# Causal masking of the attention scores shared between VectorE, ScalarE and GpSimd, with the mask events split by half

A Trainium2 kernel in raw Bass, reviewed for correctness before it was run.

## The reference

~~~python
import numpy as np
import jax
import jax.numpy as jnp
def _softmax(x, axis=-1):
    return jax.nn.softmax(x, axis=axis)
def _gelu(x):
    return jax.nn.gelu(x, approximate=True)
def _silu(x):
    return jax.nn.silu(x)
def _sigmoid(x):
    return jax.nn.sigmoid(x)
def _layernorm(x, axis=-1, eps=1e-05):
    m = jnp.mean(x, axis=axis, keepdims=True)
    v = jnp.var(x, axis=axis, keepdims=True)
    return (x - m) / jnp.sqrt(v + eps)
def _scatter_add(tgt, idx, src, axis=0):
    return tgt.at[idx].add(src)
def _segment_sum(src, seg, n):
    return jax.ops.segment_sum(src, seg, n)
kernel_name = 'mk_seq_preln_d1_jaxref_r4_aad26a'
def setup_inputs(seed: int=0):
    np.random.seed(seed)
    _w = jnp.asarray
    def _L0_attn_setup():
        import jax, jax.numpy as jnp
        import numpy as np
        N_HEADS = 16
        CHUNK = 128
        def _phi(x):
            return jax.nn.elu(x) + 1.0
        key = jax.random.key(seed)
        ks = jax.random.split(key, 5)
        d = 256
        scale = (2.0 / (d + d)) ** 0.5
        W = lambda k: jax.random.normal(k, (d, d), jnp.float32) * scale
        return {'x': jax.random.normal(ks[0], (4, 1024, d), jnp.float32), 'Wq': W(ks[1]), 'bq': jnp.zeros((d,), jnp.float32), 'Wk': W(ks[2]), 'bk': jnp.zeros((d,), jnp.float32), 'Wv': W(ks[3]), 'bv': jnp.zeros((d,), jnp.float32), 'Wo': W(ks[4]), 'bo': jnp.zeros((d,), jnp.float32)}
    _L0_attn_in = _L0_attn_setup()
    def _L0_ffn_setup():
        import jax, jax.numpy as jnp
        import numpy as np
        B, S, H, F, G = (8, 512, 256, 1024, 128)
        EPS = 1e-05
        def _dequant(q, scales, g):
            K, N = q.shape
            w = (q.astype(jnp.float32) - 128.0).reshape(K // g, g, N) * scales[:, None, :]
            return w.reshape(K, N)
        key = jax.random.key(seed)
        ks = jax.random.split(key, 8)
        x = jax.random.normal(ks[0], (B, S, H), dtype=jnp.float32)
        ln_gamma = jnp.ones((H,), jnp.float32)
        ln_beta = jnp.zeros((H,), jnp.float32)
        fc1_q = jax.random.randint(ks[1], (H, F), 0, 64, dtype=jnp.int32)
        fc2_q = jax.random.randint(ks[2], (F, H), 0, 64, dtype=jnp.int32)
        fc1_scales = jax.random.uniform(ks[3], (H // G, F), jnp.float32) * 0.02 + 0.001
        fc2_scales = jax.random.uniform(ks[4], (F // G, H), jnp.float32) * 0.02 + 0.001
        fc1_bias = jax.random.normal(ks[5], (F,), jnp.float32) * 0.02
        fc2_bias = jax.random.normal(ks[6], (H,), jnp.float32) * 0.02
        return {'x': x, 'ln_gamma': ln_gamma, 'ln_beta': ln_beta, 'fc1_q': fc1_q, 'fc1_scales': fc1_scales, 'fc1_bias': fc1_bias, 'fc2_q': fc2_q, 'fc2_scales': fc2_scales, 'fc2_bias': fc2_bias}
    _L0_ffn_in = _L0_ffn_setup()
    _d = {'L0_attn_x': _L0_attn_in['x'], 'L0_attn_Wq': _L0_attn_in['Wq'], 'L0_attn_bq': _L0_attn_in['bq'], 'L0_attn_Wk': _L0_attn_in['Wk'], 'L0_attn_bk': _L0_attn_in['bk'], 'L0_attn_Wv': _L0_attn_in['Wv'], 'L0_attn_bv': _L0_attn_in['bv'], 'L0_attn_Wo': _L0_attn_in['Wo'], 'L0_attn_bo': _L0_attn_in['bo'], 'L0_ffn_ln_gamma': _L0_ffn_in['ln_gamma'], 'L0_ffn_ln_beta': _L0_ffn_in['ln_beta'], 'L0_ffn_fc1_q': _L0_ffn_in['fc1_q'], 'L0_ffn_fc1_scales': _L0_ffn_in['fc1_scales'], 'L0_ffn_fc1_bias': _L0_ffn_in['fc1_bias'], 'L0_ffn_fc2_q': _L0_ffn_in['fc2_q'], 'L0_ffn_fc2_scales': _L0_ffn_in['fc2_scales'], 'L0_ffn_fc2_bias': _L0_ffn_in['fc2_bias']}
    _x0 = _d['L0_attn_x']
    _d['L0_attn_x'] = jax.random.normal(jax.random.fold_in(jax.random.key(seed), 1), (32, 512, 256), dtype=_x0.dtype)
    del _x0
    return _d
def reference(L0_attn_x, L0_attn_Wq, L0_attn_bq, L0_attn_Wk, L0_attn_bk, L0_attn_Wv, L0_attn_bv, L0_attn_Wo, L0_attn_bo, L0_ffn_ln_gamma, L0_ffn_ln_beta, L0_ffn_fc1_q, L0_ffn_fc1_scales, L0_ffn_fc1_bias, L0_ffn_fc2_q, L0_ffn_fc2_scales, L0_ffn_fc2_bias):
    def _L0_attn_ref(x, Wq, bq, Wk, bk, Wv, bv, Wo, bo):
        import jax, jax.numpy as jnp
        import numpy as np
        N_HEADS = 16
        CHUNK = 128
        def _phi(x):
            return jax.nn.elu(x) + 1.0
        b, s, dm = x.shape
        h = N_HEADS
        d = dm // h
        def proj(W, bias):
            y = x @ W.T + bias
            return y.reshape(b, s, h, d).transpose(0, 2, 1, 3).reshape(b * h, s, d)
        q = _phi(proj(Wq, bq))
        k = _phi(proj(Wk, bk))
        v = proj(Wv, bv)
        C = CHUNK
        n = s // C
        to_chunks = lambda t: t.reshape(b * h, n, C, d).transpose(1, 0, 2, 3)
        qc, kc, vc = (to_chunks(q), to_chunks(k), to_chunks(v))
        mask = jnp.tril(jnp.ones((C, C), bool))
        def step(carry, inp):
            S, z = carry
            qi, ki, vi = inp
            scores = jnp.einsum('bqd,bkd->bqk', qi, ki)
            scores = jnp.where(mask, scores, jnp.zeros((), scores.dtype))
            num = jnp.einsum('bqk,bkd->bqd', scores, vi) + jnp.einsum('bqd,bde->bqe', qi, S)
            kcum = jnp.cumsum(ki, axis=1) + z[:, None, :]
            den = jnp.sum(qi * kcum, axis=-1, keepdims=True)
            out = num / den
            S2 = S + jnp.einsum('bkd,bke->bde', ki, vi)
            z2 = z + ki.sum(axis=1)
            return ((S2, z2), out)
        init = (jnp.zeros((b * h, d, d), x.dtype), jnp.zeros((b * h, d), x.dtype))
        _, outs = jax.lax.scan(step, init, (qc, kc, vc))
        out = outs.transpose(1, 0, 2, 3).reshape(b, h, s, d).transpose(0, 2, 1, 3).reshape(b, s, dm)
        return out @ Wo.T + bo
    def _L0_ffn_ref(x, ln_gamma, ln_beta, fc1_q, fc1_scales, fc1_bias, fc2_q, fc2_scales, fc2_bias):
        import jax, jax.numpy as jnp
        import numpy as np
        B, S, H, F, G = (8, 512, 256, 1024, 128)
        EPS = 1e-05
        def _dequant(q, scales, g):
            K, N = q.shape
            w = (q.astype(jnp.float32) - 128.0).reshape(K // g, g, N) * scales[:, None, :]
            return w.reshape(K, N)
        residual = x
        mu = jnp.mean(x, axis=-1, keepdims=True)
        var = jnp.mean(jnp.square(x - mu), axis=-1, keepdims=True)
        h = (x - mu) * jax.lax.rsqrt(var + EPS) * ln_gamma + ln_beta
        hf = h.reshape(-1, H)
        w1 = _dequant(fc1_q, fc1_scales, G)
        y = hf @ w1 + fc1_bias
        y = jax.nn.silu(y)
        w2 = _dequant(fc2_q, fc2_scales, G)
        z = y @ w2 + fc2_bias
        return residual + 0.5 * z.reshape(residual.shape)
    x = L0_attn_x
    x = x + _L0_attn_ref(_layernorm(x, axis=-1), L0_attn_Wq, L0_attn_bq, L0_attn_Wk, L0_attn_bk, L0_attn_Wv, L0_attn_bv, L0_attn_Wo, L0_attn_bo)
    x = x + _L0_ffn_ref(_layernorm(x, axis=-1), L0_ffn_ln_gamma, L0_ffn_ln_beta, L0_ffn_fc1_q, L0_ffn_fc1_scales, L0_ffn_fc1_bias, L0_ffn_fc2_q, L0_ffn_fc2_scales, L0_ffn_fc2_bias)
    return x
_drawn_inputs = setup_inputs
def setup_inputs(seed=0):
    import zlib
    import numpy as np
    out = dict(_drawn_inputs(seed))
    spreads = {'L0_attn_bq': (0.0, 0.8),
     'L0_attn_bk': (0.0, 0.8),
     'L0_attn_bv': (0.0, 0.1),
     'L0_attn_bo': (0.0, 0.1),
     'L0_ffn_ln_gamma': (1.0, 0.2),
     'L0_ffn_ln_beta': (0.0, 0.1)}
    factors = {'L0_attn_Wq': 7.211, 'L0_attn_Wk': 3.922, 'L0_ffn_fc1_bias': 8.0, 'L0_ffn_fc2_bias': 8.0}
    for name, (base, spread) in spreads.items():
        noise = np.random.default_rng([zlib.crc32(name.encode()), seed]).standard_normal(out[name].shape)
        drawn = base * np.exp(spread * noise) if base else spread * noise
        out[name] = jnp.asarray(drawn.astype(out[name].dtype))
    for name, factor in factors.items():
        out[name] = (out[name] * factor).astype(out[name].dtype)
    return out
~~~

## The kernel before

This version passed the check below.

Parts that the change does not touch are left out, as marked.

~~~python
from contextlib import ExitStack
import concourse.bass as bass
from concourse import mybir
import numpy as np
F32 = mybir.dt.float32
F32R = mybir.dt.float32r
I32 = mybir.dt.int32
ALU = mybir.AluOpType
ACT = mybir.ActivationFunctionType
P = 128
EPS = 1e-5
class Event:
    def __init__(self, sem, per, step=1, early=0):
        self.sem, self.per, self.step, self.early = sem, per, step, early
    def done(self, instruction):
        return instruction.then_inc(self.sem, self.step)
    def value(self, batch, k):
        return (batch + self.early) * (self.per * self.step) + (k + 1) * self.step
class Waiter:
    def __init__(self, engine, i):
        self.engine, self.i, self.known = engine, i, {}
    def alone(self, event, shift=0, k=None):
        self.need(event, shift, k)
        self.engine.sem_inc(self.idle, 1)
    def need(self, event, shift=0, k=None):
        k = event.per - 1 if k is None else k
        if self.known.get((id(event), shift), -1) >= k:
# ... lines 28 to 32 left out
def build(nc, x, wq_t, bq, wk_t, bk, wv_t, bv, wo_t, bo, gamma, beta, q1, sc1, b1, q2, sc2, b2, out):
    B, S, D = x.shape
    F = q1.shape[1]
    HEADS = 16
    HD = D // HEADS
    C = S // P
    T = D // P
    HT = HEADS // T
    FT = F // P
    HALF = P // 2
    U = C * T
    HV = HT // 2
    G1, G2 = sc1.shape[0], sc2.shape[0]
    SLOTS = 4
# ... lines 47 to 49 left out
    with ExitStack() as ctx:
        def sb(name, shape, dtype=F32):
            return ctx.enter_context(nc.sbuf_tensor(name, shape, dtype))
        def bank(name):
            return ctx.enter_context(nc.psum_tensor(name, [P, 512], F32))
        def sem(name):
            return ctx.enter_context(nc.semaphore(name))
# ... lines 57 to 84 left out
        qk = sb("qk", [P, T, S])
        qh_hi, qh_lo = sb("qh_hi", [P, T, HV, S], F32R), sb("qh_lo", [P, T, HV, S], F32R)
        k_hi, k_lo = sb("k_hi", [P, T, S], F32R), sb("k_lo", [P, T, S], F32R)
        k_tok = sb("k_tok", [P, C, D])
        v_pad = sb("v_pad", [P, C, HT * T // 2, 4, HD])
        probs = [sb(f"probs{n}", [P, HT, P]) for n in range(2)]
        state = sb("state", [P, 2, T, P])
        gt_hi, gt_lo = sb("gt_hi", [P, T, S], F32R), sb("gt_lo", [P, T, S], F32R)
# ... lines 93 to 95 left out
        silu_f = sb("silu_f", [P, SLOTS, S])
        s_hi, s_lo = sb("s_hi", [P, FT, S], F32R), sb("s_lo", [P, FT, S], F32R)
        stats1, stats2 = sb("stats1", [P, C, 6]), sb("stats2", [P, C, 6])
        mv1, mv2 = sb("mv1", [P, C, 2]), sb("mv2", [P, C, 2])
        ve1, rstd1 = sb("ve1", [P, C]), sb("rstd1", [P, C])
        tiny = sb("tiny", [P, 6, C])
        stage_qkvo = {n: t for n, t in zip("qkvo", (phi_q, phi_k, k_tok, x1))}
        half_w2 = [P, FT // 2, D]
        def staged(ap, shape=None):
            ap = ap.rearrange("p a n -> p (a n)")
            return ap if shape is None else ap.rearrange("p (g n) -> p g n", n=shape[-1])
        w1_i = [staged(probs[t][:, :, :]) for t in range(T)]
        w2_i = [v_pad[:, 2 * n:2 * n + 2, :, :, :].rearrange("p c r a x -> p (c r a x)").rearrange("p (g n) -> p g n", n=D)
                for n in range(2)]
# ... lines 110 to 112 left out
        state_acc = bank("state_acc")
        sc = [bank(f"sc{r}") for r in range(2)]
        ring = [bank(f"ring{n}") for n in range(3)]
        USES = ["v1", "ht0", "ht1", "f1a", "f1b", "den0", "f2a", "f2b", "den1", "f3a", "f3b", "f4a", "f4b",
                "f5a", "f5b", "f6a", "f6b", "f7a", "f7b", "xt0", "xt1", "k0", "q0", "z0", "z1", "wo0", "wo1"]
        NEXT_USES = {"xt0", "xt1", "k0", "q0"}
        BORROWED = {"v0": state_acc, "kt0": sc[0], "kt1": sc[1], "f0a": num[0], "f0b": num[1]}
        FFN_USES = {"ht0", "ht1", "z0", "z1"} | {f"f{j}{ab}" for j in range(FT) for ab in "ab"}
        def qk_bank(is_q, m):
            return num[is_q] if m else ring_bank("kq"[is_q] + "0")
        def ring_bank(use):
            return BORROWED[use] if use in BORROWED else ring[USES.index(use) % 3]
        def ev(name, per, **more):
            return Event(sem(name), per, **more)
        load = ev("load", 1, step=16)
        ln1_st = ev("ln1_st", 1)
        ln1_mv = ev("ln1_mv", 1)
        ln1_ve = ev("ln1_ve", 1)
        ln1_r = ev("ln1_r", 1)
        xhat = ev("xhat", 1)
        e_xb = ev("e_xb", 1)
        xt_pe, xt_h, xt_l = ev("xt_pe", T), ev("xt_h", T), ev("xt_l", T)
        qk_pe, qk_exp, qk_clip, phi = ev("qk_pe", 2 * T), ev("qk_exp", 2 * T), ev("qk_clip", 2 * T), ev("phi", 2 * T)
        v_pe, v_sb = ev("v_pe", C // 2), ev("v_sb", C)
        kt_pe, kt_sb = ev("kt_pe", C // 2), ev("kt_sb", C // 2)
        kcum, qkcum = ev("kcum", T), ev("qkcum", T)
        e_kh, e_kl, e_qh, e_ql = ev("e_kh", T), ev("e_kl", T), ev("e_qh", T), ev("e_ql", T)
        sc_pe, masked = ev("sc_pe", U), ev("masked", 2 * U)
        upd_pe, snap = ev("upd_pe", C - 1), ev("snap", C - 1)
        av_pe = ev("av_pe", U)
        den_pe, den_sb, rden = ev("den_pe", T), ev("den_sb", T), ev("rden", U)
        attn, at_h, at_l = ev("attn", T), ev("at_h", T), ev("at_l", T)
        wo_pe, e_x1 = ev("wo_pe", C // 2), ev("e_x1", C // 2)
        ln2_v = ev("ln2_v", 7)
        ln2_p = ev("ln2_p", 2)
        e_hn2 = ev("e_hn2", 1)
        F_ = dict(early=1)
        e_hn, res_a, e_res = ev("e_hn", 1, **F_), ev("res_a", 1, **F_), ev("e_res", 1, **F_)
        ht_pe, ht_h, ht_l = ev("ht_pe", T, **F_), ev("ht_h", T, **F_), ev("ht_l", T, **F_)
        f_pe = ev("f_pe", T * FT, **F_)
        f_a, f_b = ev("f_a", FT, **F_), ev("f_b", FT, **F_)
        silu, sh, sl = ev("silu", FT, **F_), ev("sh", FT, **F_), ev("sl", FT, **F_)
        z_pe, e_out = ev("z_pe", C // 2, **F_), ev("e_out", C // 2, **F_)
        store = ev("store", 2, step=16, **F_)
        Waiter.idle = sem("idle")
        p_const, p_bias, p_dma = sem("p_const"), sem("p_bias"), sem("p_dma")
        p_wdma = {n: sem(f"p_wdma_{n}") for n in ("k", "q", "v", "o", "1", "2")}
        p_split_a, p_split_v, p_v, p_pe = sem("p_split_a"), sem("p_split_v"), sem("p_v"), sem("p_pe")
        LAST_READ = {
            "v1": (v_sb, 3), "ht0": (ht_l, 0), "ht1": (ht_l, 1), "den0": (den_sb, 0),
            "den1": (den_sb, 1), "z0": (e_out, 0), "z1": (e_out, 1), "wo0": (e_x1, 0), "wo1": (e_x1, 1),
            "xt0": (xt_l, 0), "xt1": (xt_l, 1), "k0": (phi, 0), "q0": (phi, 1),
        } | {f"f{j}{ab}": ((f_a, f_b)["ab".index(ab)], j) for j in range(FT) for ab in "ab"}
        def batch_shift(use):
            return -1 if use in FFN_USES else 1 if use in NEXT_USES else 0
        def free_bank(w, use, present):
            if use == "v0":
                w.need(snap, -1)
                return
            if use in ("kt0", "kt1"):
                w.need(masked, -1)
                return
            if use in ("f0a", "f0b"):
                w.need(*((phi, 0, 3) if "v1" in present else (attn, -1)))
                return
            n = USES.index(use)
            m = n - 1
            while True:
                earlier = m < 0
                other = USES[m % len(USES)]
                shift = batch_shift(other) - earlier
                exists = other in present or (earlier and not (isinstance(w.i, int) and w.i + shift >= B))
                if USES.index(other) % 3 == USES.index(use) % 3 and exists:
                    event, k = LAST_READ[other]
                    w.need(event, shift, k)
                    return
                m -= 1
        def pe_split3(e, target, pairs):
            n = 0
            for (lh, ll), (rh, rl) in pairs:
                for a, b in ((lh, rh), (lh, rl), (ll, rh)):
                    last = e.matmul(target, a, b, start=(n == 0), stop=(n == 3 * len(pairs) - 1))
                    n += 1
            return last
        def pe_projection(e, w, n, m, s, present):
            if m:
                w.need(attn, s - 1)
            else:
                free_bank(w, n + "0", present)
            cols = slice(m * P, (m + 1) * P)
            last = pe_split3(e, qk_bank("kq".index(n), m)[:, :], [
                ((w_hi[n][:, t, cols], w_lo[n][:, t, cols]), (xt_hi[:, t, :], xt_lo[:, t, :])) for t in range(T)])
            qk_pe.done(last)
        def pe_tokens(e, w, n, lhs, use, present, event):
            free_bank(w, use, present)
            for h in range(2):
                toks = slice((2 * int(use[-1]) + h) * P, (2 * int(use[-1]) + h + 1) * P)
                last = pe_split3(e, ring_bank(use)[:, h * D:(h + 1) * D], [
                    ((lhs[0][:, t, toks], lhs[1][:, t, toks]), (w_hi[n][:, t, :], w_lo[n][:, t, :])) for t in range(T)])
            event.done(last)
        def pe_transposes(e, w, src, t, use, present, event):
            free_bank(w, use, present)
            for c in range(C):
                last = e.transpose(ring_bank(use)[:, c * P:(c + 1) * P], src[:, c, t * P:(t + 1) * P], ident[:, :])
            event.done(last)
        def pe_iteration(e, i, A, Fn, N):
            w = Waiter(e, i)
            present = {u for u in USES if (Fn if u in FFN_USES else N if u in NEXT_USES else A)}
            def x_transposes():
                w.need(xhat, 1)
# ... lines 223 to 228 left out
            def fc1(j):
                if not Fn:
                    return
                w.need(ht_l, -1)
                cols = slice(j * P, (j + 1) * P)
                for t in range(T):
                    use = f"f{j}{'ab'[t]}"
                    free_bank(w, use, present)
                    e.matmul(ring_bank(use)[:, :], w1_q[:, t, cols], gt_hi[:, t, :], start=True, stop=False)
                    f_pe.done(e.matmul(ring_bank(use)[:, :], w1_q[:, t, cols], gt_lo[:, t, :], start=False, stop=True))
            def fc2(c):
                if not Fn:
                    return
                w.need(sh, -1)
                w.need(sl, -1)
                n, h = divmod(c, 2)
                if h == 0:
                    free_bank(w, f"z{n}", present)
                toks = slice(c * P, (c + 1) * P)
                last = pe_split3(e, ring_bank(f"z{n}")[:, h * D:(h + 1) * D], [
                    ((s_hi[:, j, toks], s_lo[:, j, toks]), (w2_hi[:, j, :], w2_lo[:, j, :])) for j in range(FT)])
                if h:
                    z_pe.done(last)
            def k_transposes(n):
                w.need(phi, 0, 2)
                free_bank(w, f"kt{n}", present)
                for h in range(2):
                    for t in range(T):
                        c = 2 * n + h
                        last = e.transpose(ring_bank(f"kt{n}")[:, (h * T + t) * P:(h * T + t + 1) * P],
                                           phi_k[:, t, c * P:(c + 1) * P], ident[:, :])
                kt_pe.done(last)
            def scores(u):
                c, t = divmod(u, T)
                w.need(e_kl, 0, t)
                w.need(*((masked, 0, 2 * u - 1) if u else (kt_sb, 0)))
                toks = slice(c * P, (c + 1) * P)
                for n, (ks, qs) in enumerate(((k_hi, qh_hi), (k_lo, qh_hi), (k_hi, qh_lo))):
                    if n == 0:
                        w.need(e_qh, 0, t)
                    if n == 2:
                        w.need(e_ql, 0, t)
                    for r in range(2):
                        half = slice(r * HALF, (r + 1) * HALF)
                        last = e.matmul(sc[r][:, :], ks[half, t, toks], qs[half, t, :, toks],
                                        start=(n == 0), stop=(n == 2))
                sc_pe.done(last)
            def from_state(u):
                c, t = divmod(u, T)
                if c:
                    w.need(snap, 0, c - 1)
                    e.matmul(num[t][:, c * P:(c + 1) * P], state[:, (c - 1) % 2, t, :], phi_q[:, t, c * P:(c + 1) * P],
                             start=False, stop=False, skip_group_check=True)
            def update_state(c):
                w.need(kt_sb, 0, c // 2)
                w.need(v_sb, 0, max(c, 1))
                if c:
                    w.need(snap, 0, c - 1)
                for t in range(T):
                    last = e.matmul(state_acc[:, t * P:(t + 1) * P], k_tok[:, c, t * P:(t + 1) * P],
                                    v_pad[:, c, t * HT // 2:(t + 1) * HT // 2, 0:4:3, :],
                                    start=(c == 0 and t == 0), stop=True, skip_group_check=True)
                upd_pe.done(last)
            def values(u):
                c, t = divmod(u, T)
                w.need(masked, 0, 2 * u + 1)
                w.need(v_sb, 0, c)
                if c == 0:
                    w.need(phi, 0)
                    if Fn:
                        w.need(f_b, -1, 0)
                for odd in range(2):
                    for pair in range(HT // 2):
                        last = e.matmul(
                            num[t][32 * pair:32 * pair + 32, c * P:(c + 1) * P],
                            v_pad[:, c, t * HT // 2 + pair, 2 * odd:2 * odd + 2, :],
                            probs[u % 2][:, 2 * pair + odd, :],
                            start=(c == 0 and odd == 0), stop=(odd == 1), skip_group_check=True)
                av_pe.done(last)
            def denominator(t):
                w.need(qkcum, 0, t)
                free_bank(w, f"den{t}", present)
                den_pe.done(e.matmul(ring_bank(f"den{t}")[:, :], head_ones[:, :], qk[:, t, :], start=True, stop=True))
            def project_kq(m):
# ... lines 313 to 320 left out
            project_v(0)
            if Fn:
                ffn_in()
            project_v(1)
# ... lines 325 to 338 left out
            for u in range(2, U):
                if u < 7:
                    fc1(u + 1)
                if A:
                    if u % T == 0 and u // T < C - 1:
                        update_state(u // T)
                    scores(u)
                if u == 6 and N:
                    x_transposes()
                if A:
                    from_state(u - 1)
                    values(u - 1)
            project_kq(0)
            fc2(0)
            if A:
                from_state(U - 1)
                values(U - 1)
            fc2(1)
            if A:
                w.need(at_l)
                for n in range(2):
                    pe_tokens(e, w, "o", (gt_hi, gt_lo), f"wo{n}", present, wo_pe)
            project_kq(1)
            fc2(2)
            fc2(3)
        def ve_norm_x(e, w, s):
            w.need(load, s)
            for c in range(C):
                last = e.bn_stats(stats1[:, c, :], x_in[:, c, :])
            ln1_st.done(last)
            w.alone(ln1_st, s)
            for c in range(C):
                last = e.bn_aggr(mv1[:, c, :], stats1[:, c, :])
            ln1_mv.done(last)
            w.need(ln1_mv, s)
            ln1_ve.done(e.tensor_scalar(ve1[:, :], mv1[:, :, 1], EPS, None, ALU.add))
        def ve_x_hat(e, w, s, c):
            w.need(ln1_r, s)
            w.need(xt_pe, s - 1)
            last = e.tensor_scalar(x_hat[:, c, :], x_in[:, c, :], mv1[:, c, 0:1], rstd1[:, c:c + 1],
                                   ALU.subtract, ALU.mult)
            if c == C - 1:
                xhat.done(last)
        def ve_lo(e, w, bank_, hi, lo, t, hi_event, shift, event):
            w.need(hi_event, shift, t)
            event.done(e.tensor_tensor(lo[:, t, :], bank_, hi[:, t, :].bitcast(F32), ALU.subtract))
        def ve_iteration(e, i, A, Fn, N, preparation=(None, None, None)):
            w = Waiter(e, i)
            def features(n, s):
                m, is_q = n // 2, n % 2
                w.need(qk_exp, s, n)
                w.need(av_pe, s - 1, U - T + m)
                dst = phi_q if is_q else phi_k
                phi.done(e.scalar_tensor_tensor(
                    out=dst[:, m, :], in0=qk_bank(is_q, m)[:, :], scalar=bias_qk1[:, 1 - is_q, m:m + 1],
# ... lines 394 to 397 left out
            def cumulate(t, s):
                w.need(phi, s, 2 * t)
                w.need(attn, s - 1)
                kcum.done(e.tensor_tensor_scan(qk[:, t, :], ones[:, 0:1].to_broadcast([P, S]), phi_k[:, t, :], 0.0,
                                               ALU.mult, ALU.add))
            def split_lo(t, s):
                w.need(sc_pe, s - 1, U - T + t)
                w.need(e_qh, s, t)
                for v in range(HV):
                    last = e.scalar_tensor_tensor(
                        out=qh_lo[:, t, v, :], in0=phi_q[:, t, :], scalar=head_col[:, v:v + 1],
                        in1=qh_hi[:, t, v, :].bitcast(F32), op0=ALU.mult, op1=ALU.subtract)
                e_ql.done(last)
            def ffn_sum(j):
                if not Fn:
                    return
                w.need(f_a, -1, j)
                w.need(f_pe, -1, T * j + 1)
                slot = silu_f[:, j % SLOTS, :]
                f_b.done(e.scalar_tensor_tensor(out=slot, in0=ring_bank(f"f{j}b")[:, :], scalar=scale_1[:, 1, j:j + 1],
                                                in1=slot, op0=ALU.mult, op1=ALU.add))
            def mask(u):
                w.need(sc_pe, 0, u)
                if u >= 2:
                    w.need(av_pe, 0, u - 2)
                else:
                    w.need(av_pe, -1)
                for r in range(2):
                    masked.done(e.tensor_tensor(
                        probs[u % 2][:, r * HV:(r + 1) * HV, :], sc[r][:, :].rearrange("p (h q) -> p h q", h=HV),
                        causal[:, None, :].to_broadcast([P, HV, P]), ALU.mult))
            def snapshot(c):
                w.need(upd_pe, 0, c)
                if c >= 2:
                    w.need(av_pe, 0, T * c - 1)
                else:
                    w.need(av_pe, -1)
                snap.done(e.tensor_tensor(state[:, c % 2, :, :], state_acc[:, 0:T * P].rearrange("p (t f) -> p t f", t=T),
                                          head_ones[:, None, :].to_broadcast([P, T, P]), ALU.mult))
            def reciprocals(t, n):
                w.need(den_sb, 0, t)
                part = qk[:, t, n * P:(n + 1) * P]
                rden.done(e.reciprocal(part, part))
            def final(n):
                w.need(z_pe, -1, n)
                w.need(e_res, -1)
                cs = slice(2 * n, 2 * n + 2)
                e_out.done(e.scalar_tensor_tensor(
                    out=res[:, cs, :], in0=ring_bank(f"z{n}")[:, :].rearrange("p (c d) -> p c d", c=2), scalar=0.5,
                    in1=res[:, cs, :], op0=ALU.mult, op1=ALU.add))
            if Fn:
                for t in range(T):
                    w.need(ht_h, -1, t)
                    ht_l.done(e.scalar_tensor_tensor(
                        out=gt_lo[:, t, :], in0=ring_bank(f"ht{t}")[:, :], scalar=gamma_c[:, t:t + 1],
                        in1=gt_hi[:, t, :].bitcast(F32), op0=ALU.mult, op1=ALU.subtract))
            if A:
                split_lo(1, 0)
# ... lines 456 to 469 left out
            for u in range(2, U):
                if u < 7:
                    ffn_sum(u + 1)
                if A:
                    mask(u)
                    if u % T == 0 and u // T < C - 1:
                        snapshot(u // T)
                    reciprocals(*divmod(u - 1, C))
                if N and 2 <= u < 2 + C:
                    ve_x_hat(e, w, 1, u - 2)
                if Fn and 2 <= u < 2 + C:
                    c = u - 2
                    w.need(store, -2)
                    last = e.tensor_scalar(res[:, c, :], x1[:, c, :], mv2[:, c, 0:1], tiny[:, 1, c:c + 1],
                                           ALU.subtract, ALU.mult)
                    if c == C - 1:
                        e_hn.done(last)
                if N and u == 6:
                    for t in range(T):
                        ve_lo(e, w, ring_bank(f"xt{t}")[:, :], xt_hi, xt_lo, t, xt_h, 1, xt_l)
# ... lines 490 to 553 left out
        def ac_iteration(e, i, A, Fn, N):
            w = Waiter(e, i)
            def transposed_hi(use, t, pe_event, hi, shift, event):
                w.need(pe_event, shift, t)
                event.done(e.activation(hi[:, t, :], ring_bank(use)[:, :], ACT.Copy))
# ... lines 559 to 568 left out
            def ffn_silu(j):
                if not Fn:
                    return
                slot = silu_f[:, j % SLOTS, :]
                w.need(f_b, -1, j)
                silu.done(e.activation(slot, slot, ACT.Silu))
                w.need(silu, -1, j)
                w.need(z_pe, -2)
                sh.done(e.activation(s_hi[:, j, :], slot, ACT.Copy))
            def k_split_hi(t, s):
                w.need(sc_pe, s - 1, U - T + t)
                w.need(phi, s, 2 * t)
                e_kh.done(e.activation(k_hi[:, t, :], phi_k[:, t, :], ACT.Copy))
            def q_split_hi(t, s, heads=range(HV)):
                w.need(phi, s, 2 * t + 1)
                for v in heads:
                    last = e.activation(qh_hi[:, t, v, :], phi_q[:, t, :], ACT.Copy, scale=head_col[:, v:v + 1])
                if v == HV - 1:
                    e_qh.done(last)
            def exponentials(t, s):
                for n in (2 * t, 2 * t + 1):
                    m, is_q = n // 2, n % 2
                    w.need(qk_pe, s, n)
                    if n >= 2:
                        w.need(phi, s, n - 2)
                    else:
                        w.need(phi, s - 1)
                    part = clip[:, n % 2, :]
# ... lines 597 to 599 left out
                    qk_exp.done(e.activation(part, part, ACT.Exp, scale=-1.0))
            if Fn:
                for t in range(T):
                    w.need(wo_pe, -1)
                    w.need(ht_pe, -1, t)
                    ht_h.done(e.activation(gt_hi[:, t, :], ring_bank(f"ht{t}")[:, :], ACT.Copy,
                                           scale=gamma_c[:, t:t + 1]))
            if A:
                for c in range(C):
                    w.need(v_pe, 0, c // 2)
                    if c == 0:
                        w.need(av_pe, -1)
                    h = c % 2
                    v_sb.done(e.activation(
                        v_pad[:, c, :, 0:4:3, :],
                        ring_bank(f"v{c // 2}")[:, h * D:(h + 1) * D].rearrange("p (r a x) -> p r a x", a=2, x=HD),
                        ACT.Copy))
            if A:
                for n in range(2):
                    w.need(kt_pe, 0, n)
                    w.need(upd_pe, -1)
                    kt_sb.done(e.activation(k_tok[:, 2 * n:2 * n + 2, :],
                                            ring_bank(f"kt{n}")[:, :].rearrange("p (c d) -> p c d", c=2), ACT.Copy))
            ffn_scaled(0)
            ffn_scaled(1)
            ffn_silu(0)
            if A:
                w.need(den_pe, 0, 0)
                den_sb.done(e.activation(qk[:, 0, :], ring_bank("den0")[:, :], ACT.Copy))
            ffn_scaled(2)
            ffn_silu(1)
            if A:
                w.need(den_pe, 0, 1)
                den_sb.done(e.activation(qk[:, 1, :], ring_bank("den1")[:, :], ACT.Copy))
            for j in range(3, FT - 1):
                ffn_scaled(j)
                ffn_silu(j - 1)
            ffn_scaled(FT - 1)
            if N:
                for t in range(T):
                    w.need(v_pe, 0)
                    transposed_hi(f"xt{t}", t, xt_pe, xt_hi, 1, xt_h)
            ffn_silu(FT - 2)
            ffn_silu(FT - 1)
            if N:
                e.activation(table_warm[:, 0:1], ones[:, 0:1], ACT.Exp)
                exponentials(0, 1)
            def attention_hi(t):
                if A:
                    w.need(attn, 0, t)
                    w.need(f_pe, -1)
                    at_h.done(e.activation(gt_hi[:, t, :], qk[:, t, :], ACT.Copy))
            attention_hi(0)
            if N:
                k_split_hi(0, 1)
                q_split_hi(0, 1, range(HV // 2))
            attention_hi(1)
            if N:
                q_split_hi(0, 1, range(HV // 2, HV))
                exponentials(1, 1)
                k_split_hi(1, 1)
# ... lines 661 to 665 left out
        def po_xb(e, w, s):
            w.need(load, s)
            w.need(e_x1, s - 1)
            if isinstance(w.i, int) and w.i < 0:
                e.wait_ge(p_v, V_W2)
                e.memset(v_pad[:, :, :, :, :], 0.0).then_inc(p_const, 1)
                e.wait_ge(p_v, V_BIAS_O)
            e_xb.done(e.tensor_tensor(xb[:, :, :], x_in[:, :, :], bias_o[:, None, :].to_broadcast([P, C, D]), ALU.add))
        def po_iteration(e, i, A, Fn, N):
            w = Waiter(e, i)
            def ffn_lo(j):
                if not Fn:
                    return
                w.need(sh, -1, j)
                w.need(z_pe, -2)
                sl.done(e.tensor_tensor(s_lo[:, j, :], silu_f[:, j % SLOTS, :], s_hi[:, j, :].bitcast(F32), ALU.subtract))
            if N:
                po_norm(e, w, 1)
            ffn_lo(0)
            ffn_lo(1)
            ffn_lo(2)
            for j in range(3, FT - 1):
                ffn_lo(j)
            if Fn:
                w.need(e_hn, -1)
                res_a.done(e.tensor_tensor(res[:, :, :], x1[:, :, :], res[:, :, :], ALU.add))
            ffn_lo(FT - 1)
            if Fn:
                w.need(res_a, -1)
                e_res.done(e.tensor_tensor(res[:, :, :], res[:, :, :], bias_2[:, None, :].to_broadcast([P, C, D]), ALU.add))
            def split_lo(t, s):
                w.need(e_kh, s, t)
                w.need(sc_pe, s - 1, U - T + t)
                e_kl.done(e.tensor_tensor(k_lo[:, t, :], phi_k[:, t, :], k_hi[:, t, :].bitcast(F32), ALU.subtract))
            if N:
                split_lo(0, 1)
                po_xb(e, w, 1)
            if A:
                w.need(ln2_v, 0, 2)
                ln2_p.done(e.tensor_tensor(tiny[:, 1, :], tiny[:, 0, :], minus_half[:, :], ALU.pow))
                w.need(ln2_v, 0, 5)
                ln2_p.done(e.tensor_tensor(tiny[:, 4, :], tiny[:, 3, :], minus_half[:, :], ALU.pow))
            if N:
                for t in range(T):
                    w.need(kcum, 1, t)
                    w.need(phi, 1, 2 * t + 1)
                    qkcum.done(e.tensor_tensor(qk[:, t, :], qk[:, t, :], phi_q[:, t, :], ALU.mult))
                split_lo(1, 1)
        def sp_load(e, w, s, batch):
            w.need(xhat, s - 1)
            w.need(e_xb, s - 1)
            load.done(e.dma_start(x_in[:, :, :], x_v[batch]))
        def sp_iteration(e, i, A, Fn, N, N2):
            w = Waiter(e, i)
            for n in range(2):
                if Fn:
                    w.need(e_out, -1, n)
                    cs = slice(2 * n, 2 * n + 2)
                    store.done(e.dma_start(out_v[i - 1][:, cs, :], res[:, cs, :]))
                if N2 and n == 0:
                    sp_load(e, w, 2, i + 2)
        def run(e, iteration, **kinds):
# ... lines 728 to 736 left out
        WORDER = "kqvo"
        DMAS = 8
        V_W2, V_W1, V_BIAS_O = 3, 4, 5
        V_ALL = 6
        CONSTS = 6 + 6 + 1 + 1
        def stage_of(n):
            return stage_qkvo[n][:, 0:T, 0:D]
        @block.sync
        def _(e):
# ... lines 746 to 749 left out
            for n in range(2):
                e.dma_start(w2_i[n].bitcast(I32), q2[n * F // 2:(n + 1) * F // 2, :].rearrange("(g p) n -> p g n", p=P))\
                    .then_inc(p_wdma["2"], 16)
                e.dma_start(sc2_b[n],
                            sc2[n * FT // 2:(n + 1) * FT // 2, :].rearrange("(a g) n -> a g n", a=1)
                            .to_broadcast([P, FT // 2, D])).then_inc(p_wdma["2"], 16)
            for t in range(T):
                e.dma_start(w1_i[t].bitcast(I32), q1[t * P:(t + 1) * P, :]).then_inc(p_wdma["1"], 16)
# ... lines 758 to 768 left out
        def _(e):
            with nc.allow_non_contiguous_dma("small bias vectors, a feature per partition"):
                for dst, src in ((bias_qk[:, 0, :], bq), (bias_qk[:, 1, :], bk)):
                    e.dma_start(dst, src.rearrange("(t p) -> p t", p=P)).then_inc(p_bias, 16)
                for dst, src in ((bv_c[:, :], bv), (beta_c[:, :], beta), (gamma_c[:, :], gamma), (bias_1in[:, :], b1),
                                 *((scale_1[:, t, :], sc1[t]) for t in range(T))):
                    e.dma_start(dst, src.rearrange("(t p) -> p t", p=P)).then_inc(p_dma, 16)
            e.dma_start(bias_o[:, :], bo.rearrange("(a d) -> a d", a=1).to_broadcast([P, D])).then_inc(p_dma, 16)
            e.dma_start(bias_2[:, :], b2.rearrange("(a d) -> a d", a=1).to_broadcast([P, D])).then_inc(p_dma, 16)
            for n in WORDER:
                e.wait_ge(p_wdma[n], 16)
                e.activation(w_hi[n][:, :, :], stage_of(n), ACT.Copy).then_inc(p_split_a, 1)
            early(e, ht_h, silu, sh, f_a)
            e.wait_ge(p_v, 2)
# ... lines 783 to 790 left out
        def _(e):
# ... lines 792 to 796 left out
            n = 6
            def select(ap, compare, base, pattern, mult, fill):
                nonlocal n
                e.affine_select(out=ap, in_=ap, compare_op=compare, fill=fill, base=base, pattern=pattern,
                                channel_multiplier=mult).then_inc(p_const, 1)
                n += 1
                e.wait_ge(p_const, n)
# ... lines 804 to 809 left out
            select(causal[:, :], ALU.is_ge, 0, [[1, P]], -1, 0.0)
            e.tensor_tensor(head_col[:, :], head_one[:, 0:HV], head_one[:, HV:HT], ALU.add).then_inc(p_const, 1)
            early(e, res_a, e_res, sl)
            po_iteration(e, -1, False, False, True)
            run(e, po_iteration)
        @block.vector
        def _(e):
            def weights_lo(names):
                for n in names:
                    e.wait_ge(p_split_a, WORDER.index(n) + 1)
                    e.tensor_tensor(w_lo[n][:, :, :], stage_of(n), w_hi[n][:, :, :].bitcast(F32), ALU.subtract)\
                        .then_inc(p_split_v, 1)
            def projections():
                weights_lo("kq")
                e.wait_ge(p_bias, 16 * 2)
                e.tensor_scalar(bias_qk1[:, :, :], bias_qk[:, :, :], 1.0, None, ALU.add).then_inc(p_v, 1)
                e.tensor_scalar(bias_qkm[:, :, :], bias_qk[:, :, :], -1.0, None, ALU.mult).then_inc(p_v, 1)
            def ffn_weights():
                e.wait_ge(p_wdma["2"], 16 * 4)
# ... lines 829 to 838 left out
            e.wait_ge(p_pe, 1)
            e.tensor_tensor(bias_o[:, :], sc[0][:, 0:D], bias_o[:, :], ALU.add).then_inc(p_v, 1)
            e.tensor_scalar(bias_2[:, :], bias_2[:, :], 0.5, None, ALU.mult).then_inc(p_v, 1)
            e.wait_ge(p_pe, 2)
            e.tensor_tensor(beta_w1[:, :, :], sc[1][:, 0:T * FT].rearrange("p (t j) -> p t j", t=T), scale_1[:, :, :],
                            ALU.mult).then_inc(p_v, 1)
            e.wait_ge(p_v, V_ALL + 1)
            e.tensor_tensor(beta_w1[:, 0, :], beta_w1[:, 0, :], beta_w1[:, 1, :], ALU.add).then_inc(p_v, 1)
            e.wait_ge(p_v, V_ALL + 2)
            e.tensor_tensor(bias_1[:, :], beta_w1[:, 0, :], bias_1in[:, :], ALU.add).then_inc(p_v, 1)
            for n in range(2):
                e.wait_ge(p_split_a, len(WORDER) + 1 + n)
                rows = slice(n * FT // 2, (n + 1) * FT // 2)
                last = e.tensor_tensor(w2_lo[:, rows, :], w2_f[n][:, :, :], w2_hi[:, rows, :].bitcast(F32), ALU.subtract)
# ... lines 853 to 855 left out
        def _(e):
# ... lines 857 to 871 left out
            e.wait_ge(p_v, V_ALL + 1)
            e.wait_ge(p_split_v, len(WORDER))
            run(e, pe_iteration)
_INS = ["x", "wq_t", "bq", "wk_t", "bk", "wv_t", "bv", "wo_t", "bo", "gamma", "beta", "q1", "sc1", "b1", "q2", "sc2", "b2"]
def kernel(L0_attn_x, L0_attn_Wq, L0_attn_bq, L0_attn_Wk, L0_attn_bk, L0_attn_Wv, L0_attn_bv, L0_attn_Wo, L0_attn_bo,
# ... lines 877 to 887 left out
    for name in _INS:
        a = np.ascontiguousarray(values[name])
        arrays[f"in_{name}"] = a
        args.append(nc.dram_tensor(f"in_{name}", a.shape, mybir.dt.from_np(a.dtype), kind="ExternalInput").ap())
    out = nc.dram_tensor("out", arrays["in_x"].shape, F32, kind="ExternalOutput").ap()
# ... lines 893 to 896 left out
~~~

## The change

The change takes work off VectorE in the attention loop. For score units 2 to 5, ScalarE copies the second half of the scores out of PSUM into `probs`, and GpSimd multiplies that copy by the causal mask in place. VectorE keeps the first half of every unit and both halves of units 0, 1, 6 and 7. The `masked` event becomes one event per half, and a new `copied` event lets TensorE overwrite `sc[1]` as soon as ScalarE has read it, without waiting for the mask.

~~~diff
--- before.py
+++ after.py
@@ -136,9 +136,12 @@
         v_pe, v_sb = ev("v_pe", C // 2), ev("v_sb", C)
         kt_pe, kt_sb = ev("kt_pe", C // 2), ev("kt_sb", C // 2)
         kcum, qkcum = ev("kcum", T), ev("qkcum", T)
         e_kh, e_kl, e_qh, e_ql = ev("e_kh", T), ev("e_kl", T), ev("e_qh", T), ev("e_ql", T)
-        sc_pe, masked = ev("sc_pe", U), ev("masked", 2 * U)
+        sc_pe = ev("sc_pe", U)
+        masked = [ev(f"masked{r}", U) for r in range(2)]
+        POOL_MASKS = (2, 3, 4, 5)
+        copied = ev("copied", len(POOL_MASKS))
         upd_pe, snap = ev("upd_pe", C - 1), ev("snap", C - 1)
         av_pe = ev("av_pe", U)
         den_pe, den_sb, rden = ev("den_pe", T), ev("den_sb", T), ev("rden", U)
         attn, at_h, at_l = ev("attn", T), ev("at_h", T), ev("at_l", T)
@@ -169,9 +172,9 @@
             if use == "v0":
                 w.need(snap, -1)
                 return
             if use in ("kt0", "kt1"):
-                w.need(masked, -1)
+                w.need(masked[int(use[-1])], -1)
                 return
             if use in ("f0a", "f0b"):
                 w.need(*((phi, 0, 3) if "v1" in present else (attn, -1)))
                 return
@@ -260,16 +263,21 @@
                 kt_pe.done(last)
             def scores(u):
                 c, t = divmod(u, T)
                 w.need(e_kl, 0, t)
-                w.need(*((masked, 0, 2 * u - 1) if u else (kt_sb, 0)))
+                if u == 0:
+                    w.need(kt_sb, 0)
                 toks = slice(c * P, (c + 1) * P)
                 for n, (ks, qs) in enumerate(((k_hi, qh_hi), (k_lo, qh_hi), (k_hi, qh_lo))):
                     if n == 0:
                         w.need(e_qh, 0, t)
                     if n == 2:
                         w.need(e_ql, 0, t)
                     for r in range(2):
+                        if r and u - 1 in POOL_MASKS:
+                            w.need(copied, 0, POOL_MASKS.index(u - 1))
+                        elif u:
+                            w.need(masked[r], 0, u - 1)
                         half = slice(r * HALF, (r + 1) * HALF)
                         last = e.matmul(sc[r][:, :], ks[half, t, toks], qs[half, t, :, toks],
                                         start=(n == 0), stop=(n == 2))
                 sc_pe.done(last)
@@ -290,9 +298,10 @@
                                     start=(c == 0 and t == 0), stop=True, skip_group_check=True)
                 upd_pe.done(last)
             def values(u):
                 c, t = divmod(u, T)
-                w.need(masked, 0, 2 * u + 1)
+                for r in range(2):
+                    w.need(masked[r], 0, u)
                 w.need(v_sb, 0, c)
                 if c == 0:
                     w.need(phi, 0)
                     if Fn:
@@ -360,8 +369,19 @@
                     pe_tokens(e, w, "o", (gt_hi, gt_lo), f"wo{n}", present, wo_pe)
             project_kq(1)
             fc2(2)
             fc2(3)
+        def half_probs(u, r):
+            return probs[u % 2][:, r * HV:(r + 1) * HV, :]
+        def mask_half(e, w, u, r):
+            w.need(sc_pe, 0, u)
+            if u >= 2:
+                w.need(av_pe, 0, u - 2)
+            else:
+                w.need(av_pe, -1)
+            masked[r].done(e.tensor_tensor(
+                half_probs(u, r), sc[r][:, :].rearrange("p (h q) -> p h q", h=HV),
+                causal[:, None, :].to_broadcast([P, HV, P]), ALU.mult))
         def ve_norm_x(e, w, s):
             w.need(load, s)
             for c in range(C):
                 last = e.bn_stats(stats1[:, c, :], x_in[:, c, :])
@@ -416,17 +436,10 @@
                 slot = silu_f[:, j % SLOTS, :]
                 f_b.done(e.scalar_tensor_tensor(out=slot, in0=ring_bank(f"f{j}b")[:, :], scalar=scale_1[:, 1, j:j + 1],
                                                 in1=slot, op0=ALU.mult, op1=ALU.add))
             def mask(u):
-                w.need(sc_pe, 0, u)
-                if u >= 2:
-                    w.need(av_pe, 0, u - 2)
-                else:
-                    w.need(av_pe, -1)
-                for r in range(2):
-                    masked.done(e.tensor_tensor(
-                        probs[u % 2][:, r * HV:(r + 1) * HV, :], sc[r][:, :].rearrange("p (h q) -> p h q", h=HV),
-                        causal[:, None, :].to_broadcast([P, HV, P]), ALU.mult))
+                for r in range(1 if u in POOL_MASKS else 2):
+                    mask_half(e, w, u, r)
             def snapshot(c):
                 w.need(upd_pe, 0, c)
                 if c >= 2:
                     w.need(av_pe, 0, T * c - 1)
@@ -630,11 +643,18 @@
             ffn_silu(1)
             if A:
                 w.need(den_pe, 0, 1)
                 den_sb.done(e.activation(qk[:, 1, :], ring_bank("den1")[:, :], ACT.Copy))
+            def copy_scores(u):
+                if A and u in POOL_MASKS:
+                    w.need(sc_pe, 0, u)
+                    w.need(av_pe, 0, u - 2)
+                    copied.done(e.activation(half_probs(u, 1), sc[1][:, :].rearrange("p (h q) -> p h q", h=HV), ACT.Copy))
             for j in range(3, FT - 1):
                 ffn_scaled(j)
+                copy_scores(j - 1)
                 ffn_silu(j - 1)
+            copy_scores(FT - 2)
             ffn_scaled(FT - 1)
             if N:
                 for t in range(T):
                     w.need(v_pe, 0)
@@ -682,16 +702,17 @@
             if N:
                 po_norm(e, w, 1)
             ffn_lo(0)
             ffn_lo(1)
-            ffn_lo(2)
-            for j in range(3, FT - 1):
+            for j in range(2, FT):
+                if A and j in POOL_MASKS:
+                    w.need(copied, 0, POOL_MASKS.index(j))
+                    masked[1].done(e.tensor_tensor(half_probs(j, 1), half_probs(j, 1),
+                                                   causal[:, None, :].to_broadcast([P, HV, P]), ALU.mult))
                 ffn_lo(j)
             if Fn:
                 w.need(e_hn, -1)
                 res_a.done(e.tensor_tensor(res[:, :, :], x1[:, :, :], res[:, :, :], ALU.add))
-            ffn_lo(FT - 1)
-            if Fn:
                 w.need(res_a, -1)
                 e_res.done(e.tensor_tensor(res[:, :, :], res[:, :, :], bias_2[:, None, :].to_broadcast([P, C, D]), ALU.add))
             def split_lo(t, s):
                 w.need(e_kh, s, t)
~~~

## The check

The check is the build for the chip, then a run in the instruction-level simulator with its race detector on. The run must end, and the outputs must be finite and agree with the reference within bounds. The ways it can end:

A. it passes
B. a data race: two accesses to the same memory (SBUF, PSUM or DRAM) that nothing orders, a PSUM bank conflict among them
C. a semaphore race: a wait that different increments can meet, or an increment or clear that is not ordered with a wait and can change what the wait sees
D. deadlock or hang: instructions wait on each other for ever, whether the build finds the cycle, the simulator stops, or the run times out
E. NaN or inf turns up in an output or on the way
F. wrong values: finite, but they differ from the reference by more than the check allows
G. a read of memory that was never written or still holds another tile's data, or an access out of bounds
H. the build refuses the kernel: no space, an operand or instruction that the hardware rules do not allow, or a check of the builder such as low-precision accumulation
I. the chip stops the program with an error

## The review, before the run

The sizes are C = 4, T = 2, U = 8, HV = 4 and FT = 8. Each score half is 4 × 128 = 512 fp32, which is one PSUM bank.

**Counts.** `masked[0]` gets eight VectorE increments per batch. `masked[1]` gets VectorE increments for u = 0, 1, 6, 7 and Pool increments for u = 2..5, also eight. `copied` gets four. These match `per`, and all three engines guard on `A`, so the totals are right on every trip.

**Order of increments on `masked[1]`.** Two engines now increment one counting semaphore, so every hand-over between them whose count a wait asks for must be ordered.
- VectorE u = 1 to Pool u = 2 is ordered. `scores(2)` for r = 1 waits `masked[1]` for unit 1, `copied` follows `sc_pe(2)`, and Pool waits `copied`.
- Pool u = 5 to VectorE u = 6 is the doubtful one. `mask_half(6, 1)` waits `sc_pe` of 6 and `av_pe` of 4.
  - `scores(6)` waits `copied` index 3 for r = 1, because `u - 1 in POOL_MASKS`. That is ScalarE's copy, not Pool's multiply.
  - `av_pe(4)` implies Pool's multiply for unit 4 only.
  - PE issues `values(5)`, the first consumer of Pool's unit 5, after `scores(6)`.
  - `ffn_sum(7)` leads through `f_a(7)` to slot 3 of `silu_f`. The wait for that slot needs at most Pool's `ffn_lo(3)`, which comes before Pool's masks 4 and 5.
  - When `Fn` is false even that link is absent.

No shown line orders Pool's sixth increment before VectorE's increment for unit 6.

With batch 0, `values(5)` waits `masked[1] >= 6`. Units 0 to 4 give 5. The sixth count can come from Pool finishing unit 5 or from VectorE finishing unit 6. In the second case PE reads `probs[1][:, 4:8, :]` while Pool is still multiplying it in place.

Timing favours Pool. Its 512 two-input elements take about 1.1 µs at roughly 2.6 cycles each (the Trainium skill, "GPSIMD Engine Reference"). VectorE must first wait for the rest of `scores(6)` and then do two PSUM passes of over 0.5 µs each. Values would probably come out right, but that is timing and not ordering.

The other waits on this semaphore hold. `values(4)` needs 5, and VectorE u = 6 cannot run before `av_pe(4)`. `scores(7)` and `values(6)` need 7, which takes both doubtful increments. VectorE u = 7 waits `sc_pe(7)`, behind that 7. `kt1` waits for all eight of the previous batch.

**PSUM banks.** `sc[1]` is read by ScalarE for u = 2..5, and the next `scores` waits `copied` before writing r = 1. `sc[0]` is guarded by `masked[0]`. ScalarE on `sc[1]` and VectorE on `sc[0]` use different banks. GpSimd touches only SBUF.

**`probs` reuse.** `copy_scores(u)` waits `av_pe(u - 2)`, so the previous reader of that buffer has finished. Pool waits the matching `copied` before its in-place multiply.

**Deadlock.** ScalarE does `ffn_scaled(k+1)`, `copy_scores(k)`, `ffn_silu(k)`. PE does `fc1(k+1)`, `scores(k)`, `values(k-1)`.
- On ScalarE, bank waits for `fc1(k+1)` reach at most `f_a(k)`, which is before `copy_scores(k-1)`.
- Pool's mask k follows `ffn_lo(k-1)`, whose `sh(k-1)` is earlier on ScalarE than `copied(k)`.
- `ffn_lo(7)` now precedes `res_a`, but `silu(7)` does not depend on `res_a`. No cycle found.

**Shapes, dtypes, numerics.** The copy and the multiply are fp32 with matching three-dimensional views. The mask factor is unchanged, and `causal` is complete before Pool's loop. All halves are written before they are read.

The least trusted place is `masked[1].done` on Pool for unit 5 against `mask_half(e, w, 6, 1)` on VectorE. This is first a semaphore fault: one wait value reachable through two unordered increments. The data race on `probs[1]` is its consequence.

Chances: A 14%, B 14%, C 65%, D 3%, E 0.5%, F 1.5%, G 0.5%, H 1%, I 0.5%.

Forecast: C

## The result

The version failed with a semaphore race.

~~~text
SemaphoreRace: PE (I-1746) waits for semaphore $126 masked1 >= 6, which can be met by Pool (I-674) (incremented it to 6) and also by DVE (I-1003) (incremented it to 7): on hardware the wait may pass after either.
~~~

## The repair

A later version passed the same check. Against the failing version:

~~~diff
--- before.py
+++ after.py
@@ -132,21 +132,27 @@
         xhat = ev("xhat", 1)
         e_xb = ev("e_xb", 1)
         xt_pe, xt_h, xt_l = ev("xt_pe", T), ev("xt_h", T), ev("xt_l", T)
         qk_pe, qk_exp, qk_clip, phi = ev("qk_pe", 2 * T), ev("qk_exp", 2 * T), ev("qk_clip", 2 * T), ev("phi", 2 * T)
         v_pe, v_sb = ev("v_pe", C // 2), ev("v_sb", C)
         kt_pe, kt_sb = ev("kt_pe", C // 2), ev("kt_sb", C // 2)
         kcum, qkcum = ev("kcum", T), ev("qkcum", T)
         e_kh, e_kl, e_qh, e_ql = ev("e_kh", T), ev("e_kl", T), ev("e_qh", T), ev("e_ql", T)
         sc_pe = ev("sc_pe", U)
-        masked = [ev(f"masked{r}", U) for r in range(2)]
         POOL_MASKS = (2, 3, 4, 5)
-        copied = ev("copied", len(POOL_MASKS))
+        VE_MASKS = [range(U), [u for u in range(U) if u not in POOL_MASKS]]
+        masked = [ev(f"masked{r}", len(VE_MASKS[r])) for r in range(2)]
+        copied, po_masked = ev("copied", len(POOL_MASKS)), ev("po_masked", len(POOL_MASKS))
+        def need_masked(w, u, r):
+            if u in VE_MASKS[r]:
+                w.need(masked[r], 0, VE_MASKS[r].index(u))
+            else:
+                w.need(po_masked, 0, POOL_MASKS.index(u))
         upd_pe, snap = ev("upd_pe", C - 1), ev("snap", C - 1)
         av_pe = ev("av_pe", U)
         den_pe, den_sb, rden = ev("den_pe", T), ev("den_sb", T), ev("rden", U)
         attn, at_h, at_l = ev("attn", T), ev("at_h", T), ev("at_l", T)
         wo_pe, e_x1 = ev("wo_pe", C // 2), ev("e_x1", C // 2)
         ln2_v = ev("ln2_v", 7)
         ln2_p = ev("ln2_p", 2)
         e_hn2 = ev("e_hn2", 1)
         F_ = dict(early=1)
@@ -270,19 +276,19 @@
                 for n, (ks, qs) in enumerate(((k_hi, qh_hi), (k_lo, qh_hi), (k_hi, qh_lo))):
                     if n == 0:
                         w.need(e_qh, 0, t)
                     if n == 2:
                         w.need(e_ql, 0, t)
                     for r in range(2):
                         if r and u - 1 in POOL_MASKS:
                             w.need(copied, 0, POOL_MASKS.index(u - 1))
                         elif u:
-                            w.need(masked[r], 0, u - 1)
+                            need_masked(w, u - 1, r)
                         half = slice(r * HALF, (r + 1) * HALF)
                         last = e.matmul(sc[r][:, :], ks[half, t, toks], qs[half, t, :, toks],
                                         start=(n == 0), stop=(n == 2))
                 sc_pe.done(last)
             def from_state(u):
                 c, t = divmod(u, T)
                 if c:
                     w.need(snap, 0, c - 1)
                     e.matmul(num[t][:, c * P:(c + 1) * P], state[:, (c - 1) % 2, t, :], phi_q[:, t, c * P:(c + 1) * P],
@@ -294,19 +300,19 @@
                     w.need(snap, 0, c - 1)
                 for t in range(T):
                     last = e.matmul(state_acc[:, t * P:(t + 1) * P], k_tok[:, c, t * P:(t + 1) * P],
                                     v_pad[:, c, t * HT // 2:(t + 1) * HT // 2, 0:4:3, :],
                                     start=(c == 0 and t == 0), stop=True, skip_group_check=True)
                 upd_pe.done(last)
             def values(u):
                 c, t = divmod(u, T)
                 for r in range(2):
-                    w.need(masked[r], 0, u)
+                    need_masked(w, u, r)
                 w.need(v_sb, 0, c)
                 if c == 0:
                     w.need(phi, 0)
                     if Fn:
                         w.need(f_b, -1, 0)
                 for odd in range(2):
                     for pair in range(HT // 2):
                         last = e.matmul(
                             num[t][32 * pair:32 * pair + 32, c * P:(c + 1) * P],
@@ -700,19 +706,19 @@
                 w.need(z_pe, -2)
                 sl.done(e.tensor_tensor(s_lo[:, j, :], silu_f[:, j % SLOTS, :], s_hi[:, j, :].bitcast(F32), ALU.subtract))
             if N:
                 po_norm(e, w, 1)
             ffn_lo(0)
             ffn_lo(1)
             for j in range(2, FT):
                 if A and j in POOL_MASKS:
                     w.need(copied, 0, POOL_MASKS.index(j))
-                    masked[1].done(e.tensor_tensor(half_probs(j, 1), half_probs(j, 1),
+                    po_masked.done(e.tensor_tensor(half_probs(j, 1), half_probs(j, 1),
                                                    causal[:, None, :].to_broadcast([P, HV, P]), ALU.mult))
                 ffn_lo(j)
             if Fn:
                 w.need(e_hn, -1)
                 res_a.done(e.tensor_tensor(res[:, :, :], x1[:, :, :], res[:, :, :], ALU.add))
                 w.need(res_a, -1)
                 e_res.done(e.tensor_tensor(res[:, :, :], res[:, :, :], bias_2[:, None, :].to_broadcast([P, C, D]), ALU.add))
             def split_lo(t, s):
                 w.need(e_kh, s, t)
~~~

## Which parts matter

Each of these was run through the same check:

- only the part of the repair at lines 141 to 143 (from `masked = [ev(f"masked{r}", U) for r in range(2)]`) of the failing version: failed with a semaphore race, as before
- the repair without its part at lines 279 to 279 (from `w.need(masked[r], 0, u - 1)`) of the failing version: deadlocked ("DeadlockException: Deadlock detected! / simulate(): machine quiescent with 42 timeline(s) still parked — deadlock: /   core 0 I-1010: parked on SemWait { wait: SyncWait { sync_type: semaphore, id: 124, ant_name: Some("sc_pe"), wait_mode: sem_ge_imm, wait_value: Some(8), wait_reg: None }, receive_overhead_ns: 11 }")
- the repair without its part at lines 303 to 303 (from `w.need(masked[r], 0, u)`) of the failing version: deadlocked ("DeadlockException: Deadlock detected! / simulate(): machine quiescent with 39 timeline(s) still parked — deadlock: /   core 0 I-1678: parked on DeviceAcquire { device: Engine { engine: PE, component: WAIT_STAGE }, role: OTHER, parts: DeviceParts { mask: 65535, mode: 0 } }")
- the repair without its part at lines 709 to 709 (from `masked[1].done(e.tensor_tensor(half_probs(j, 1), half_probs(j, 1),`) of the failing version: deadlocked ("DeadlockException: Deadlock detected! / simulate(): machine quiescent with 39 timeline(s) still parked — deadlock: /   core 0 I-1678: parked on DeviceAcquire { device: Engine { engine: PE, component: WAIT_STAGE }, role: OTHER, parts: DeviceParts { mask: 65535, mode: 0 } }")

## Why

**The fault.** The change lets two engines increment one counting semaphore, `masked[1]`. VectorE does so in `mask_half` for units 0, 1, 6 and 7. GpSimd does so for units 2 to 5, in `masked[1].done(e.tensor_tensor(half_probs(j, 1), half_probs(j, 1),`. A count that falls between two equal increments shows which of them has arrived only if their order is fixed. At the hand-over from unit 5 to unit 6 nothing shown fixes that order.

**The arithmetic.** `masked[1]` has `per` = 8 and step 1, so `value` gives 8·batch + k + 1. The value 6 is batch 0, k = 5. Only `values(5)` asks for k = 5, through `w.need(masked[r], 0, u)`. `scores(6)` takes `copied` for r = 1.

Units 0 to 4 supply five increments. The sixth is meant to be Pool's for unit 5. In `mask_half`, VectorE's increment for unit 6 waits only for `sc_pe` of 6 and `av_pe` of 4:
- `scores(6)` waits `copied` index 3. That is ScalarE's copy of unit 5, which comes before Pool's multiply.
- `av_pe` of 4 shows only that Pool finished unit 4.

So VectorE's unit 6 and Pool's unit 5 are unordered. In the simulated run Pool took the count to 6 and DVE took it to 7. That DVE increment is unit 6, because `scores(7)` waits for count 7, so VectorE's unit 7 can only make it 8. With the two swapped, VectorE supplies the 6 and `values(5)` can start while Pool is still multiplying `probs[1][:, 4:8, :]`. This is the pair that the message names.

**The cure.** The repair gives Pool its own event, `po_masked`. It cuts `masked[1]` to VectorE's four units, and `need_masked` selects the semaphore and index for each unit. Each count now has one incrementing engine, in program order. `values(5)` waits for the fourth `po_masked`, which only Pool's unit 5 can supply. This adds the missing order and does not merely quiet the checker.

**What the parts show.**
- The definitions at 141 to 143 alone leave the race. Pool still increments `masked[1]`, and `values(5)` in batch 0 still computes 6.
- Without 709, Pool never increments `po_masked`. On PE, `values(2)` comes after `scores(3)` and waits for `po_masked` for ever.
- Without 303, `values(2)` asks `masked[1]` for 3. VectorE gives 2 before unit 6, and `scores(6)` comes after `values(2)` on PE, so the third cannot arrive. The printed deadlock is the same as without 709.
- Without 279, `scores(7)` asks `masked[1]` for 7, while only units 0, 1 and 6 have incremented it. The eighth `sc_pe` never comes, and the message shows a wait for 8.

Lines 303 and 709 remove the ambiguity. Line 279 is needed because the units are renumbered: its old wait for 7 already took in both unordered increments and was unambiguous.

Splitting the masks by half, the `copied` event and the move of `ffn_lo(FT - 1)` ahead of `res_a` all stay in the passing version and are not faults in themselves.

**Not settled.** The message names no unit and no batch; they are counted out from `value`. It is also not shown how close VectorE's unit 6 comes to Pool's unit 5. A version that keeps one semaphore and makes VectorE wait for Pool's unit 5 before unit 6 is not run.

## On a chip

It can do harm on a chip: if VectorE finishes unit 6 before Pool finishes unit 5, TensorE can multiply scores that are still unmasked, and the outputs can then be wrong, with nothing in the code shown to report it. This rests on the waits in the code and on the tool's words "on hardware the wait may pass after either". Only timing, which no run on a chip shown here measures, would keep the order right.

## The review in hindsight

The review was right in letter, semaphore, wait value and pair of increments. The deciding step was reading what `scores(6)` waits for: "That is ScalarE's copy, not Pool's multiply." It then showed that `av_pe(4)` covers Pool's unit 4 only and that `values(5)` follows `scores(6)` on PE.

It tested both hand-overs of `masked[1]` separately. The one from VectorE's unit 1 to Pool's unit 2 is ordered, and the one from Pool's unit 5 to VectorE's unit 6 is not. It also did not let its estimate that "Timing favours Pool" count as an order.

One link was softer than it reads. The claim that slot 3 of `silu_f` needs at most Pool's `ffn_lo(3)` depends on the body of `ffn_scaled`, which is in lines left out. The conclusion was worded accordingly, as "No shown line orders".

## What to carry to other kernels

When part of a job moves to another engine, check whether both engines now increment one counting semaphore. At each hand-over, look for a wait that makes the later engine's increment follow the earlier one's. A new event that frees a buffer early, as `copied` does here, can bypass the wait that would have ordered the two. A semaphore for each incrementing engine cured this case, but the definitions, the increments and every renumbered wait had to change together: three partial repairs deadlocked and one left the race.
